# A change to a kernel

A Trainium2 kernel in raw Bass. Each change is traced through the code before it is run; then its result is given, and at the end why.

## The inputs

The reference program's inputs, by name, type and shape:

~~~text
x: float32 [3327, 128]
adj: float32 [3327, 3327]
L0_gnn_weight: float32 [256, 128]
L0_gnn_bias: float32 [128]
L0_ffn_hl_w: float32 [4, 32, 128]
L0_ffn_hl_b: float32 [4, 32]
L0_ffn_wq: float32 [4, 4, 32, 32]
L0_ffn_wk: float32 [4, 32, 32]
L0_ffn_wv: float32 [4, 32, 32]
L0_ffn_gate_w: float32 [4, 4, 128]
L0_ffn_gate_b: float32 [4, 4]
L0_ffn_ln_g: float32 [32]
L0_ffn_ln_b: float32 [32]
L0_ffn_fc1_w: float32 [32, 32]
L0_ffn_fc1_b: float32 [32]
L0_ffn_fc2_w: float32 [32, 32]
L0_ffn_fc2_b: float32 [32]
L0_ffn_fnorm_g: float32 [32]
L0_ffn_fnorm_b: float32 [32]
L0_ffn_fgate_w: float32 [4, 128]
L1_gnn_W1: float32 [128, 16]
L1_gnn_W2: float32 [16, 128, 128]
L1_gnn_b: float32 [16, 128]
L1_ffn_router_w: float32 [32, 128]
L1_ffn_router_b: float32 [32]
L1_ffn_W1: float32 [32, 128, 32]
L1_ffn_b1: float32 [32, 32]
L1_ffn_W2: float32 [32, 32, 128]
L1_ffn_b2: float32 [32, 128]
~~~

## The kernel

This version passes the check below. Parts that the changes do not touch are left out, as marked.

~~~python
from contextlib import ExitStack
import concourse.bass as bass
from concourse import mybir
ALU = mybir.AluOpType
ACT = mybir.ActivationFunctionType
X = mybir.AxisListType.X
F32 = mybir.dt.float32
F32R = mybir.dt.float32r
BF16 = mybir.dt.bfloat16
U32 = mybir.dt.uint32
P = 128
N = 3327
NT = -(-N // P)
NP = NT * P
D = 128
QT = 4
BLK = QT * P
NB = NT // QT
LT = NT - NB * QT
NH, NE, HD = 4, 4, 32
NODE_K = 16
ME, MH = 32, 32
EC = ME * MH // P
PIECES = ((0, 7), (7, 13), (13, 20), (20, 26))
SCORE_SCALE = float(HD) ** 0.5
MASKED = -1e30
# ... lines 27 to 33 stand in the diff
    ("wq", P, NH * P), ("first_rows", P, NE),
)
PACK_POST = (
    ("ident", P, P), ("ones_row", 1, P), ("rep", P, NH * P), ("gate_w", P, NH * NE * NE),
    ("gate_b", P, NH * NE), ("ln_g", P, HD), ("ln_b", P, HD), ("fnorm_g", P, HD), ("fnorm_b", P, HD),
    ("fc1", P, D), ("fc2", P, D), ("fc1_b", 1, D), ("fc2_b", 1, D), ("fgateT", P, NH),
    ("node_w", P, NODE_K), ("node_b", NODE_K, D), ("node_w2", P, NODE_K * D),
)
PACK_MOE = (
    ("ident", P, P), ("ones_row", 1, P), ("routerT", P, ME), ("router_b", 1, ME), ("iota", P, ME),
    ("w1", P, ME * MH), ("b1", P, EC), ("w2", P, EC * D), ("b2", ME, D), ("rep", ME, ME * MH),
)
def pack_width(pack):
    return sum(cols for _, _, cols in pack)
def pack_views(tile, pack):
    views, at = {}, 0
    for name, rows, cols in pack:
        views[name] = tile[0:rows, at:at + cols]
        at += cols
    return views
def wait(eng, sem, value):
    if not isinstance(value, int) or value > 0:
        eng.wait_ge(sem, value)
class Links:
    def __init__(self, eng, sem, start=0, spare=None):
        self.eng, self.sem, self.start, self.n, self.spare = eng, sem, start, 0, spare
    def __call__(self, ins, apart=False):
        self.n += 1
        ins.then_inc(self.sem, 1)
        self.eng.wait_ge(self.sem, self.start + self.n)
        if apart:
            self.apart()
    def apart(self):
        self.eng.memset(self.spare, 0.0)
def layernorm_head(dve, link, src, cen, sq, stat, width, eps, std_asked):
    shape = list(src.shape)
    s0, s1 = stat
    link(dve.tensor_reduce(s0, src, X, ALU.add))
    link(dve.scalar_tensor_tensor(cen, s0.unsqueeze(len(shape) - 1).to_broadcast(shape), -1.0 / width, src, ALU.mult, ALU.add))
    link(dve.tensor_tensor(sq, cen, cen, ALU.mult))
    link(dve.tensor_reduce(s1, sq, X, ALU.add))
    dve.tensor_scalar(s1, s1, 1.0 / width, eps, ALU.mult, ALU.add).then_inc(std_asked, 1)
def layernorm_tail(dve, link, cen, stat, shape):
    s0, s1 = stat
    link(dve.reciprocal(s1, s0))
    return s1.unsqueeze(len(shape) - 1).to_broadcast(shape)
def gnn0_program(nc, x_in, adj_main, adj_last, pack_in, xres, xn, sxT, kst, vals):
    with ExitStack() as ctx:
        sb = lambda name, shape, dt=F32: ctx.enter_context(nc.sbuf_tensor(f"g_{name}", shape, dt))
        ps = lambda name: ctx.enter_context(nc.psum_tensor(f"gp_{name}", [P, 512], F32))
        sem = lambda name: ctx.enter_context(nc.semaphore(f"g_{name}"))
        wp = sb("wp", [P, pack_width(PACK_GNN0)])
        w = pack_views(wp, PACK_GNN0)
        adj = sb("adj", [P, NT, BLK])
        FIRST = ((0, 7), (7, 13), (13, 20), (20, 26))
        cen, sq = sb("cen", [P, 7, D]), sb("sq", [P, 7, D])
        st, spare = sb("st", [P, 2, 7]), sb("spare", [1, 1])
# ... lines 91 to 105 stand in the diff
        def for_blocks(eng, body):
            body(0, QT)
            with eng.Fori(1, NB) as b:
                body(b, QT)
            body(NB, LT)
        @block.sync
        def _(sp):
            sp.dma_start(xres[:], x_in.rearrange("(t p) d -> p t d", p=P)).then_inc(x_landed, 16)
            sp.dma_start(wp[:], pack_in).then_inc(pack_landed, 16)
            def load(b, width, src):
                for i, (k0, k1) in enumerate(PIECES):
                    wait(sp, adj_used, len(PIECES) * (b - 1) + i + 1)
                    sp.dma_start(adj[:, k0:k1, 0:width], src[:, k0:k1, :]).then_inc(adj_landed[i], 16)
            load(0, BLK, adj_main[0])
            with sp.Fori(1, NB) as b:
                load(b, BLK, adj_main[bass.ds(b, 1)].rearrange("o p k m -> (o p) k m"))
            load(NB, LT * P, adj_last)
        @block.vector
        def _(dve):
            link = Links(dve, links)
            dve.wait_ge(x_landed, 16)
            for g, (t0, t1) in enumerate(FIRST):
                n = t1 - t0
                stat = (st[:, 0, 0:n], st[:, 1, 0:n])
                layernorm_head(dve, link, xres[:, t0:t1, :], cen[:, 0:n, :], sq[:, 0:n, :], stat, D, LN_EPS, var_ready)
                dve.wait_ge(std_ready, g + 1)
                rstd = layernorm_tail(dve, link, cen[:], stat, [P, n, D])
                dve.tensor_tensor(xn[:, t0:t1, :], cen[:, 0:n, :], rstd, ALU.mult).then_inc(xn_ready, 1)
                dve.wait_ge(xn_ready, g + 1)
            def body(b, nt):
                link = Links(dve, links, STARTS + b * LINKS)
                xb = xres[:, bass.ds(b * QT, nt), :]
                width = nt * P
                dve.wait_ge(h_ready, b + 1)
                dve.scalar_tensor_tensor(xb, ps_h[:, 0:width].rearrange("p (t d) -> p t d", d=D), 0.0, xb,
                                         ALU.max, ALU.add).then_inc(x_updated, 1)
                dve.wait_ge(x_updated, b + 1)
                dve.memset(spare[:], 0.0)
                stat = (st[:, 0, 0:nt], st[:, 1, 0:nt])
                layernorm_head(dve, link, xb, cen[:, 0:nt, :], sq[:, 0:nt, :], stat, D, LN_EPS, var_ready)
                dve.wait_ge(std_ready, len(FIRST) + b + 1)
                rstd = layernorm_tail(dve, link, cen[:], stat, [P, nt, D])
# ... lines 148 to 155 stand in the diff
        def _(act):
            for g, (t0, t1) in enumerate(FIRST):
                act.wait_ge(var_ready, g + 1)
                act.activation(st[:, 0, 0:t1 - t0], st[:, 1, 0:t1 - t0], ACT.Sqrt).then_inc(std_ready, 1)
            def sums(b, nt):
                width = nt * P
                act.wait_ge(adj_used, len(PIECES) * (b + 1))
                wait(act, h_ready, b)
                act.copy(near[:, 0:width], ps_near[:, 0:width]).then_inc(near_copied, 1)
                act.wait_ge(xn_turned, b + 1)
                act.copy(xnT[:, 0:width], ps_v[:, 0:width]).then_inc(xnT_copied, 1)
            def keys(b, nt):
                width = nt * P
                act.wait_ge(var_ready, len(FIRST) + b + 1)
                act.activation(st[:, 0, 0:nt], st[:, 1, 0:nt], ACT.Sqrt).then_inc(std_ready, 1)
                act.wait_ge(row_turned, b + 1)
                act.copy(hT[:, 0:width], ps_turn[:, 0:width]).then_inc(hT_ready, 1)
                act.wait_ge(sx_summed, b + 1)
# ... lines 174 to 183 stand in the diff
            sums(0, QT)
            with act.Fori(1, NB) as b:
                keys(b - 1, QT)
                sums(b, QT)
            keys(NB - 1, QT)
            sums(NB, LT)
# ... lines 190 to 195 stand in the diff
                pool.tensor_copy(xnb[:, 0:nt, :], xn[:, bass.ds(b * QT, nt), :]).then_inc(xn_staged, 1)
            for_blocks(pool, stage)
        @block.tensor
        def _(pe):
            pe.wait_ge(pack_landed, 16)
            def piece(b, nt, i):
                k0, k1 = PIECES[i]
                pe.wait_ge(adj_landed[i], 16 * (b + 1))
                pe.wait_ge(xn_ready, i + 1)
                if i == 0:
                    wait(pe, near_copied, b)
                for k in range(k0, k1):
                    last = pe.matmul(ps_near[:, 0:nt * P], xn[:, k, :], adj[:, k, 0:nt * P],
                                     start=(k == 0), stop=(k == NT - 1))
                last.then_inc(adj_used, 1)
            def turn_xn(b, nt):
                pe.wait_ge(xn_staged, b + 1)
                wait(pe, v_ready, b)
                for j in range(nt):
                    last = pe.matmul(ps_v[:, j * P:(j + 1) * P], xnb[:, j, :], w["ident"], start=True, stop=True)
                last.then_inc(xn_turned, 1)
            def layer(b, nt):
                pe.wait_ge(near_copied, b + 1)
                pe.wait_ge(xnT_copied, b + 1)
                wait(pe, sx_ready, 2 * b)
                for j in range(nt):
                    cols = slice(j * P, (j + 1) * P)
                    pe.matmul(ps_h[:, cols], xnT[:, cols], w["w_self"], start=True, stop=False)
                    pe.matmul(ps_h[:, cols], near[:, cols], w["w_near"], start=False, stop=False)
                    last = pe.matmul(ps_h[:, cols], w["ones_row"], w["bias"], start=False, stop=True)
                last.then_inc(h_ready, 1)
            def turn_row(b, nt):
                pe.wait_ge(row_ready, b + 1)
                for j in range(nt):
                    last = pe.matmul(ps_turn[:, j * P:(j + 1) * P], h[:, j, :], w["ident"], start=True, stop=True)
                last.then_inc(row_turned, 1)
            def project(b, nt):
                pe.wait_ge(hT_ready, b + 1)
                pe.wait_ge(x_updated, b + 1)
                pe.matmul(ps_h[:, 0:nt * P], w["hl_wT"], hT[:, 0:nt * P], start=True, stop=True).then_inc(sx_summed, 1)
# ... lines 236 to 244 stand in the diff
                last.then_inc(v_summed, 1)
            def sums_beside(b, nt, b0, nt0):
                piece(b, nt, 0)
                turn_row(b0, nt0)
                piece(b, nt, 1)
                project(b0, nt0)
                piece(b, nt, 2)
                keys(b0, nt0)
                piece(b, nt, 3)
                turn_xn(b, nt)
                layer(b, nt)
            for i in range(len(PIECES)):
                piece(0, QT, i)
            turn_xn(0, QT)
            layer(0, QT)
            with pe.Fori(1, NB) as b:
                sums_beside(b, QT, b - 1, QT)
            sums_beside(NB, LT, NB - 1, QT)
            turn_row(NB, LT)
            project(NB, LT)
            keys(NB, LT)
def attention_program(nc, pack_in, sxT, kst, vals, rsum, o_scratch, prefetch):
    with ExitStack() as ctx:
        sb = lambda name, shape, dt=F32: ctx.enter_context(nc.sbuf_tensor(f"a_{name}", shape, dt))
        sem = lambda name: ctx.enter_context(nc.semaphore(f"a_{name}"))
        wp = sb("wp", [P, pack_width(PACK_ATT)])
        w = pack_views(wp, PACK_ATT)
        ident16, mask_rows, mask_cols = (sb(n, [P, P], BF16) for n in ("ident16", "mask_rows16", "mask_cols16"))
        kstat, vstat = sb("kstat", [P, BLK], F32R), sb("vstat", [P, QT, HD])
        qst = [sb(f"qst{i}", [P, NE, BLK], F32R) for i in range(2)]
        probs = [sb(f"probs{i}", [P, NE, BLK]) for i in range(QT)]
        pair_sum = [sb(f"pair_sum{i}", [P, NE, BLK]) for i in range(2)]
        m, m_chunk, m2 = sb("m", [P, 16]), sb("m_chunk", [P, 16]), sb("m2", [P, 16, 2])
        spare, zeros = sb("spare", [1, 1]), sb("zeros", [P, BLK], BF16)
        nothing = sb("nothing", [P, 1])
        o_tile, l_tile = [sb(f"o_tile{i}", [P, BLK]) for i in range(2)], sb("l_tile", [P, BLK])
        ps_slot = [ctx.enter_context(nc.psum_tensor(f"ap_slot{i}", [P, 512], F32)) for i in range(2)]
        ps_score = [ctx.enter_context(nc.psum_tensor(f"ap_score{i}", [P, 2, 512], F32)) for i in range(2)]
        ps_o = ctx.enter_context(nc.psum_tensor("ap_o", [P, 512], F32))
        ps_l = ctx.enter_context(nc.psum_tensor("ap_l", [P, 512], F32))
        pack_landed, masks_ready, m_cleared = sem("pack_landed"), sem("masks_ready"), sem("m_cleared")
        slot_ready, slot_free, q_high_ready, chunk_merged, max_half, max_split = (
            sem(x) for x in ("slot_ready", "slot_free", "q_high_ready", "chunk_merged", "max_half", "max_split"))
        keys_staged, vals_staged, scores_ready, probs_ready, o_summed = (
            sem(x) for x in ("keys_staged", "vals_staged", "scores_ready", "probs_ready", "o_summed"))
        pair_added, l_summed = ([sem(f"{x}{i}") for i in range(2)] for x in ("pair_added", "l_summed"))
        shifted, q_repeated = sem("shifted"), sem("q_repeated")
        pair_cleared = sem("pair_cleared")
        o_copied, l_copied, o_stored = sem("o_copied"), sem("l_copied"), [sem(f"o_stored{i}") for i in range(2)]
        block = ctx.enter_context(nc.Block())
        def keys_before(b, nt, n):
            return 8 * b * (b + 1) + n * (QT * b + nt)
        def chunks_before(b, n):
            return 2 * b * (b + 1) + n * (b + 1)
        def diagonal_groups(nt):
            groups = []
            for j in range(nt):
                together = BLK // P // (j + 1)
                groups += [(j, e, together) for e in range(0, NE, together)]
            return groups
        def first_slot(b):
            diagonal = len(diagonal_groups(QT))
            if first(b):
                return Slot(diagonal + 3, (diagonal + 3) % 2)
            last = diagonal - len(diagonal_groups(LT)) + (QT - LT) * NE * NB if isinstance(b, int) and b == NB else 0
            return Slot(2 + diagonal + 32 * b * b + (4 * diagonal - 4) * b - last, diagonal % 2)
        class Slot:
            def __init__(self, at, odd):
                self.at, self.odd = at, odd
            def take(self):
                at, odd = self.at, self.odd
                self.at, self.odd = at + 1, 1 - odd
                return at, ps_slot[odd]
            def jump(self, at):
                self.at = at
        def first(b):
            return isinstance(b, int) and b == 0
        def following(b, nt, next_nt, n, far=1):
            if n + far < NH:
                return b, nt, n + far
# ... lines 325 to 336 left out
        def _(sp):
            sp.dma_start(wp[:], pack_in).then_inc(pack_landed, 16)
            prefetch(sp)
            def body(b, nt, next_nt):
                for n in range(NH):
                    sp.wait_ge(o_copied, NH * b + n + 1)
                    sp.dma_start(o_scratch[bass.ds(b, 1), :, n, 0:nt * P].rearrange("o p s -> (o p) s"),
# ... lines 344 to 373 left out
        def _(act):
            def stage_keys(n, first_tile, tiles, keys):
                wait(act, scores_ready, 2 * keys)
                act.copy(kstat[:, 0:tiles * P], kst[:, n, bass.ds(first_tile * P, tiles * P)]).then_inc(keys_staged, 1)
            def stage_values(n, first_tile, tiles, keys):
                wait(act, o_summed, keys)
                act.copy(vstat[:, 0:tiles, :], vals[:, bass.ds(first_tile, tiles), n * HD:(n + 1) * HD])\
                    .then_inc(vals_staged, 1)
            def queries(unit, slot):
# ... lines 383 to 385 left out
                for e in range(NE):
                    act.activation(qst[n % 2][0:HD, e, 0:nt * P], to[e * HD:(e + 1) * HD, 0:nt * P], ACT.Copy,
                                   scale=SCORE_SCALE).then_inc(q_high_ready, 1)
                act.wait_ge(q_high_ready, NE * (NH * b + n + 1))
                act.copy(qst[n % 2][HD:2 * HD, :, 0:nt * P], qst[n % 2][0:HD, :, 0:nt * P]).then_inc(q_repeated, 1)
            def copy_sums(unit):
                b, nt, n = unit
                act.wait_ge(l_summed[1], chunks_before(b, n + 1))
                act.copy(l_tile[:, 0:nt * P], ps_l[:, 0:nt * P]).then_inc(l_copied, 1)
            def chunk(n, first_tile, tiles, keys, chunk_at, diagonal, width, before):
                stage_values(n, first_tile, tiles, keys)
                for i in range(tiles):
                    wait(act, pair_added[i // 2], chunk_at)
                    for p in range(2):
                        act.wait_ge(scores_ready, 2 * (keys + i) + p + 1)
                        cols = slice(i * P if diagonal else 0, width)
# ... lines 402 to 405 left out
            def body(b, nt, next_nt):
                slot = first_slot(b)
                width = nt * P
                for n in range(NH):
# ... lines 410 to 428 left out
                    act.copy(o_tile[n % 2][:, 0:width], ps_o[:, 0:width]).then_inc(o_copied, 1)
# ... lines 430 to 441 left out
        def _(dve):
            dve.memset(m[:], 0.0).then_inc(m_cleared, 1)
            dve.memset(nothing[:], 0.0).then_inc(masks_ready, 1)
            dve.memset(zeros[:], 0.0).then_inc(masks_ready, 1)
# ... lines 446 to 450 left out
            def queries(unit, at, frees):
                b, nt, n = unit
                for e in range(NE):
                    if e == 0:
                        dve.wait_ge(q_high_ready, NE * (NH * b + n + 1))
                    last = dve.scalar_tensor_tensor(qst[n % 2][2 * HD:3 * HD, e, 0:nt * P], at[e * HD:(e + 1) * HD, 0:nt * P],
                                                    SCORE_SCALE, qst[n % 2][0:HD, e, 0:nt * P].bitcast(F32),
                                                    ALU.mult, ALU.subtract)
# ... lines 459 to 471 left out
            def chunk_maxima(unit, slot, c):
                b, nt, n = unit
                dve.wait_ge(chunk_merged, 2 * b * (b - 1) + n * b + 1 + c)
                maxima(slot, m_chunk, [(j, e, 1) for j in range(nt) for e in range(NE)], BLK)
                dve.wait_ge(slot_free, slot.at)
                dve.tensor_tensor(m[:], m[:], m_chunk[:], ALU.max).then_inc(chunk_merged, 1)
            def shift(unit, slot, far):
# ... lines 479 to 483 left out
                dve.scalar_tensor_tensor(m2[:, :, 1], m[:], -1.0, m2[:, :, 0], ALU.mult, ALU.subtract)\
# ... lines 485 to 488 left out
                shape = [HD, 2, nt, P]
                for pair in (slice(0, 2), slice(2, 4)):
                    rows = qst[n % 2][3 * HD:, pair, 0:nt * P].rearrange("r e (j s) -> r e j s", s=P)
                    mine = w["sel"][3 * HD:].rearrange("r (e j) -> r e j", j=QT)[:, pair, 0:nt].unsqueeze(3).to_broadcast(shape)
                    dve.tensor_tensor(rows, at[3 * HD:, 0:P].unsqueeze(1).unsqueeze(1).to_broadcast(shape), mine,
# ... lines 494 to 499 left out
            def invert_sums(unit, slot):
# ... lines 501 to 505 left out
                dve.reciprocal(rsum[:, bass.ds(b * QT, nt), n * NE:(n + 1) * NE],
# ... lines 507 to 539 left out
        def _(pe):
            pe.wait_ge(pack_landed, 16)
            pe.wait_ge(masks_ready, 5)
            def queries(unit, slot):
# ... lines 544 to 546 left out
                pe.matmul(to[:, 0:nt * P], w["wq"][:, n * P:(n + 1) * P], sxT[:, bass.ds(b * BLK, nt * P)],
                          start=True, stop=True).then_inc(slot_ready, 1)
            def for_max(unit, slot, j, first_e, together, c):
# ... lines 550 to 553 left out
                width = (j + 1) * P if diagonal else BLK
                for i in range(together):
                    at = i * width
                    last = pe.matmul(to[:, at:at + width], qst[n % 2][0:3 * HD, first_e + i, j * P:(j + 1) * P],
                                     kst[0:3 * HD, n, bass.ds((b if diagonal else c) * BLK, width)], start=True, stop=True)
# ... lines 559 to 571 left out
            def outputs(keys, i, cols, start):
                pe.wait_ge(probs_ready, 2 * (keys + i) + 2)
                for e in range(NE):
                    last = pe.matmul(ps_o[e * HD:(e + 1) * HD, cols], vstat[:, i, :], probs[i][:, e, cols],
                                     start=start, stop=True, skip_group_check=True)
                last.then_inc(o_summed, 1)
            def sums(g, chunks, unit):
# ... lines 579 to 582 left out
                for e in range(NE):
                    last = pe.matmul(ps_l[e * HD:(e + 1) * HD, 0:nt * P], w["ones32"], pair_sum[g][:, e, 0:nt * P],
                                     start=False, stop=True, skip_group_check=True)
                last.then_inc(l_summed[g], 1)
            def zero_sums():
                pe.matmul(ps_l[:], zeros[:, 0:P], zeros[:], start=True, stop=True, skip_group_check=True)
# ... lines 589 to 597 left out
            def chunk(unit, slot, ahead, maxima, before, keys, chunk_at, tiles, diagonal, queries_at=None):
                b, nt, n = unit
                width = nt * P
                cols = [slice(i * P if diagonal else 0, width) for i in range(tiles)]
# ... lines 602 to 653 left out
            def turn_max(unit, slot):
# ... lines 655 to 658 left out
                pe.matmul(to[3 * HD:, 0:P], m2[:].rearrange("p g h -> p (g h)"), w["ident"], start=True, stop=True)\
# ... lines 660 to 700 left out
def post_program(nc, pack_landed, wp, o_scratch, xres, sxT, rsum, z, nb, prefetch):
    with ExitStack() as ctx:
        sb = lambda name, shape, dt=F32: ctx.enter_context(nc.sbuf_tensor(f"p_{name}", shape, dt))
        ps = lambda name: ctx.enter_context(nc.psum_tensor(f"pp_{name}", [P, 512], F32))
        sem = lambda name: ctx.enter_context(nc.semaphore(f"p_{name}"))
        w = pack_views(wp, PACK_POST)
        o_in, onT = sb("o_in", [P, NH, BLK]), sb("onT", [P, NH, BLK])
        sxb, turnT, hT, nodeT = sb("sxb", [P, BLK]), sb("turnT", [P, BLK]), sb("hT", [P, BLK]), sb("nodeT", [NODE_K, BLK])
        h, cen, sq = (sb(n, [P, QT, D]) for n in ("h", "cen", "sq"))
        fh, fcen, fsq, relu, nz, row = (sb(n, [P, QT, D]) for n in ("fh", "fcen", "fsq", "relu", "nz", "row"))
# ... lines 711 to 714 left out
        prod, zprod = sb("prod", [P, QT, 512]), [sb(f"zprod{i}", [P, NODE_K * D]) for i in range(2)]
        node, spare = sb("node", [P, QT, NODE_K]), sb("spare", [1, 1])
        bank, ps_turn, ps_out, ps_z = [ps(f"bank{i}") for i in range(4)], ps("turn"), ps("out"), [ps(f"z{i}") for i in range(2)]
        links, flinks, z_links = sem("links"), sem("flinks"), sem("z_links")
        (o_landed, sx_staged, sx_spread, masked, gates_ready, gates_read, outs_ready, out0_mixed, sx_turned,
         exp_asked, exp_ready, fexp_asked, fexp_ready, var_ready, std_ready, fvar_ready, fstd_ready, mixed,
         row_ready, turned, turn_copied, fc_ready, fgate_ready, node_ready, nodeT_ready,
         node_copied, nb_ready, nb_copied, z_ready, z_scaled, z_summed) = (sem(x) for x in (
# ... lines 723 to 728 left out
        def row_view(tile, nt):
            return tile[:, 0:nt * P].rearrange("p (t d) -> p t d", d=D)
        def heads_view(tile, nt):
            return tile[:, 0:nt, :].rearrange("p t (n d) -> p (t n) d", d=HD)
# ... lines 733 to 744 left out
        def _(sp):
            def step(mix, ffn, zsum, ahead):
                if ahead:
                    b, nt = ahead
                    wait(sp, masked, NH * b)
                    sp.dma_start(o_in[:, :, 0:nt * P], o_scratch[bass.ds(b, 1), :, :, 0:nt * P].rearrange("o p n s -> (o p) n s"))\
# ... lines 751 to 754 left out
        def _(pool):
            def sum_z(b, nt):
                for j in range(nt):
# ... lines 758 to 760 left out
                    width = NODE_K * D // 2
                    while width > D:
                        link(pool.tensor_tensor(terms[:, 0:width], terms[:, 0:width], terms[:, width:2 * width], ALU.add))
                        width //= 2
                    pool.tensor_tensor(z[:, bass.ds(b * QT + j, 1), :].rearrange("p o f -> p (o f)"),
                                       terms[:, 0:D], terms[:, D:2 * D], ALU.add).then_inc(z_summed, 1)
# ... lines 767 to 770 left out
        def _(act):
            def scale_z(zsum, first, last):
# ... lines 773 to 775 left out
                for s in range(first, min(last, 4 * nt)):
# ... lines 777 to 780 left out
                    for i in range(4):
                        k = 4 * q + i
                        last_one = act.activation(zprod[j % 2][:, k * D:(k + 1) * D], ps_z[q % 2][:, i * D:(i + 1) * D],
                                                  ACT.Identity, scale=node[:, j, k:k + 1])
# ... lines 785 to 788 left out
            def turn(ffn, i, to):
                b, nt = ffn
                act.wait_ge(turned, 4 * b + i)
                act.copy(to[:, 0:nt * P], ps_turn[:, 0:nt * P]).then_inc(turn_copied, 1)
# ... lines 793 to 795 left out
            def step(mix, ffn, zsum, ahead):
                if zsum:
# ... lines 798 to 800 left out
                    act.copy(nodeT[:, 0:znt * P], ps_out[0:NODE_K, 0:znt * P]).then_inc(nodeT_ready, 1)
                if ffn:
                    turn(ffn, 1, turnT)
                if zsum:
                    act.wait_ge(nb_ready, zb + 1)
                    act.copy(nb[:, bass.ds(zb * QT, znt), :], row_view(ps_out, znt)).then_inc(nb_copied, 1)
# ... lines 807 to 815 left out
                if ahead:
                    ab, ant = ahead
                    wait(act, sx_turned, ab)
                    act.copy(sxb[:, 0:ant * P], sxT[:, bass.ds(ab * BLK, ant * P)]).then_inc(sx_staged, 1)
# ... lines 820 to 837 left out
        def _(dve):
            dve.wait_ge(pack_landed, 16)
            def softmax_top(link, g, top, total, read, asked):
# ... lines 841 to 843 left out
                dve.tensor_tensor(g, g, top.unsqueeze(2).to_broadcast(shape), ALU.subtract).then_inc(asked, 1)
# ... lines 845 to 857 left out
            class Mix:
                def __init__(self, b, nt):
# ... lines 860 to 862 left out
                    self.rs = rsum[:, bass.ds(b * QT, nt), :].rearrange("p t (n e) -> p (t n) e", e=NE)
# ... lines 864 to 888 left out
                def mix(self):
                    b, nt, link = self.b, self.nt, self.link
                    dve.wait_ge(outs_ready, b + 1)
                    for j in range(nt):
                        shape = [P, NH * NE, HD]
                        gs = gate[:, j * NH:(j + 1) * NH, :].rearrange("p n e -> p (n e)").unsqueeze(2).to_broadcast(shape)
                        last = dve.tensor_tensor(prod[:, j, :].rearrange("p (g d) -> p g d", d=HD),
                                                 bank[j][:].rearrange("p (g d) -> p g d", d=HD), gs, ALU.mult)
# ... lines 897 to 900 left out
                    link(dve.tensor_reduce(self.hv, prod[:, 0:nt, :].rearrange("p t (n e d) -> p (t n) d e", e=NE, d=HD),
                                           X, ALU.add))
                def layernorm_asked(self):
# ... lines 904 to 907 left out
                    layernorm_head(dve, link, self.hv, heads_view(cen, nt), heads_view(sq, nt), self.stat, HD,
# ... lines 909 to 917 left out
            class FeedForward:
                def __init__(self, b, nt):
# ... lines 920 to 925 left out
                    self.xb = xres[:, bass.ds(b * QT, nt), :]
# ... lines 927 to 931 left out
                def layernorm_asked(self):
# ... lines 933 to 936 left out
                    layernorm_head(dve, link, self.hv, heads_view(fcen, nt), heads_view(fsq, nt), self.stat, HD,
# ... lines 938 to 946 left out
                def update(self):
# ... lines 948 to 950 left out
                    fg = self.g.rearrange("p t n -> p (t n)").unsqueeze(2).to_broadcast([P, self.groups, HD])
                    link(dve.tensor_tensor(heads_view(fcen, nt), self.hv, fg, ALU.mult))
                    link(dve.tensor_tensor(self.xb, self.xb, fcen[:, 0:nt, :], ALU.add), apart=True)
                    layernorm_head(dve, link, self.xb, fcen[:, 0:nt, :], fsq[:, 0:nt, :], self.row_stat, D, LN_EPS, fvar_ready)
                def row(self):
                    dve.wait_ge(fstd_ready, 2 * self.b + 2)
                    layernorm_rest(self.link, row[:, 0:self.nt, :], fcen[:, 0:self.nt, :], self.row_stat).then_inc(row_ready, 1)
# ... lines 958 to 962 left out
            def step(mix, ffn, zsum, ahead):
# ... lines 964 to 983 left out
                if f:
                    f.gates()
                    f.update()
                    f.row()
# ... lines 988 to 991 left out
        def _(pe):
# ... lines 993 to 1009 left out
            def spread_sx(b, nt):
                pe.wait_ge(sx_staged, b + 1)
                wait(pe, mixed, b)
                for n in range(NH):
                    pe.matmul(bank[n][:, 0:nt * P], w["rep"][:, n * P:(n + 1) * P], sxb[:, 0:nt * P],
# ... lines 1015 to 1030 left out
            def turn_sx(b, nt):
                pe.wait_ge(out0_mixed, b + 1)
                for j in range(nt):
                    last = pe.matmul(bank[0][:, j * P:(j + 1) * P], sxb[:, j * P:(j + 1) * P], w["ident"],
                                     start=True, stop=True)
                last.then_inc(sx_turned, 1)
            def fc(b, nt, layer):
# ... lines 1038 to 1040 left out
                for j in range(nt):
                    cols = slice(j * P, (j + 1) * P)
# ... lines 1043 to 1058 left out
            def node_bias(b, nt):
                pe.wait_ge(nodeT_ready, b + 1)
                for j in range(nt):
                    cols = slice(j * P, (j + 1) * P)
                    last = pe.matmul(ps_out[:, cols], nodeT[:, cols], w["node_b"], start=True, stop=True)
                last.then_inc(nb_ready, 1)
            def step(mix, ffn, zsum, ahead):
                if zsum:
                    turn(*zsum, 4, row)
# ... lines 1068 to 1101 left out
def moe_program(nc, adj_main, adj_last, pack_landed, adj_landed, wp, adj, out, xres, z, nb):
    with ExitStack() as ctx:
        sb = lambda name, shape, dt=F32: ctx.enter_context(nc.sbuf_tensor(f"m_{name}", shape, dt))
        ps = lambda name: ctx.enter_context(nc.psum_tensor(f"mp_{name}", [P, 512], F32))
        sem = lambda name: ctx.enter_context(nc.semaphore(f"m_{name}"))
        w = pack_views(wp, PACK_MOE)
        near, hT, ohT = sb("near", [P, BLK]), sb("hT", [P, BLK]), sb("ohT", [ME, BLK])
        ohT16, rep16 = sb("ohT16", [ME, BLK], BF16), sb("rep16", [ME, ME * MH], BF16)
        x3, h, cen, sq, out_tile = (sb(n, [P, QT, D]) for n in ("x3", "h", "cen", "sq", "out"))
# ... lines 1111 to 1113 left out
        hid, hsel = sb("hid", [P, EC, BLK]), sb("hsel", [P, EC, BLK])
        ps_near, ps_turn, ps_logits, ps_out = ps("near"), ps("turn"), ps("logits"), ps("out")
        ps_hid, ps_sel = [ps(f"hid{i}") for i in range(2)], [ps(f"sel{i}") for i in range(2)]
        (adj_used, near_copied, near_turned, links, var_ready, std_ready, h_ready, h_turned, hT_ready,
         logits_ready, logits_read, onehot_ready, onehot_turned, ohT_ready, rep_ready, hid_ready, hid_relu,
         sel_ready, hid_chosen, out_ready, out_added, out_stored) = (sem(n) for n in (
# ... lines 1120 to 1134 left out
        def _(sp):
            def step(products, choice, final):
                if products and not (isinstance(products[0], int) and products[0] == 0):
                    b, nt = products
                    src = adj_last if isinstance(b, int) and b == NB else (
                        adj_main[bass.ds(b, 1)].rearrange("o p k m -> (o p) k m"))
# ... lines 1141 to 1143 left out
                if final:
                    b, nt = final
                    sp.wait_ge(out_added, b + 1)
                    sp.dma_start(out.rearrange("(t p) d -> p t d", p=P)[:, bass.ds(b * QT, nt), :],
# ... lines 1148 to 1151 left out
        def _(dve):
            dve.wait_ge(pack_landed, 16)
            dve.tensor_copy(rep16[:], w["rep"]).then_inc(rep_ready, 1)
            def choose(b, nt):
                link = Links(dve, links, b * LINKS, spare[:])
                tiles = slice(0, nt)
                rows = bass.ds(b * QT, nt)
                stat = (st[:, 0, tiles], st[:, 1, tiles])
                shape = [P, nt, D]
                dve.wait_ge(near_turned, b + 1)
                link(dve.tensor_tensor(x3[:, tiles, :], ps_turn[:, 0:nt * D].rearrange("p (t d) -> p t d", d=D),
                                       nb[:, rows, :], ALU.add))
                link(dve.scalar_tensor_tensor(x3[:, tiles, :], x3[:, tiles, :], 0.0, xres[:, rows, :],
                                              ALU.max, ALU.add))
                layernorm_head(dve, link, x3[:, tiles, :], cen[:, tiles, :], sq[:, tiles, :], stat, D, LN_EPS, var_ready)
# ... lines 1167 to 1191 left out
            def finish(b, nt):
                dve.wait_ge(out_ready, b + 1)
                wait(dve, out_stored, 16 * b)
                dve.scalar_tensor_tensor(out_tile[:, 0:nt, :], ps_out[:, 0:nt * D].rearrange("p (t d) -> p t d", d=D),
# ... lines 1196 to 1204 left out
        def _(act):
            def step(products, choice, final):
                if choice:
# ... lines 1208 to 1212 left out
                    act.copy(hT[:, 0:width], ps_turn[:, 0:width]).then_inc(hT_ready, 1)
                    for c in range(EC):
                        act.wait_ge(hid_ready, b * EC + c + 1)
                        act.activation(hid[:, c, 0:width], ps_hid[c % 2][:, 0:width], ACT.Relu,
                                       bias=w["b1"][:, c:c + 1]).then_inc(hid_relu, 1)
                    act.wait_ge(onehot_turned, b + 1)
                    act.copy(ohT16[:, 0:width], ps_turn[0:ME, 0:width]).then_inc(ohT_ready, 1)
                    act.copy(ohT[:, 0:width], ps_turn[0:ME, 0:width]).then_inc(ohT_ready, 1)
                if products:
                    b, nt = products
                    act.wait_ge(adj_used, len(PIECES) * (b + 1))
                    act.copy(near[:, 0:nt * P], ps_near[:, 0:nt * P]).then_inc(near_copied, 1)
# ... lines 1225 to 1227 left out
        def _(pe):
            pe.wait_ge(pack_landed, 16)
            pe.wait_ge(rep_ready, 1)
            def columns(nt):
                return [slice(j * P, (j + 1) * P) for j in range(nt)]
# ... lines 1233 to 1265 left out
            def expert_out(b, nt):
# ... lines 1267 to 1269 left out
                for cols in columns(nt):
                    for c in range(EC):
                        pe.matmul(ps_out[:, cols], hsel[:, c, cols], w["w2"][:, c * D:(c + 1) * D], start=(c == 0), stop=False)
                    last = pe.matmul(ps_out[:, cols], ohT[:, cols], w["b2"], start=False, stop=True)
                last.then_inc(out_ready, 1)
            def adj_products(products, first, last):
                if not products:
                    return
                b, nt = products
                for i, (k0, k1) in enumerate(PIECES):
                    for k in range(max(k0, first), min(k1, last)):
                        if k == k0:
                            pe.wait_ge(adj_landed[i], 16 * (b + 1))
                        if k == 0:
                            wait(pe, near_copied, b)
                        ins = pe.matmul(ps_near[:, 0:nt * P], z[:, k, :], adj[:, k, 0:nt * P],
                                        start=(k == 0), stop=(k == NT - 1))
                        if k == k1 - 1:
                            ins.then_inc(adj_used, 1)
            def step(products, choice, final):
                if final:
                    expert_out(*final)
                if not choice:
                    adj_products(products, 0, NT)
                    return
                near_rows(*choice)
                adj_products(products, 0, 8)
                turn_h(*choice)
                adj_products(products, 8, 10)
                route(*choice)
                for c in range(EC):
                    hidden(*choice, c)
                    if c > 0:
                        adj_products(products, 9 + c, 10 + c)
                turn_choice(*choice)
                adj_products(products, 17, 19)
                for c in range(EC):
                    select(*choice, c)
                    if c > 0:
                        adj_products(products, 17 + c + 1, 17 + c + 2)
                adj_products(products, 26, NT)
            run(pe, step)
def model_program(nc, x_in, adj_main, adj_last, pack_gnn0, pack_att, pack_post, pack_moe, o_scratch, out):
    with ExitStack() as ctx:
        rows = lambda ctx, name, width=D: ctx.enter_context(nc.sbuf_tensor(name, [P, NT, width], F32))
        pack = lambda ctx, name, columns: ctx.enter_context(nc.sbuf_tensor(name, [P, pack_width(columns)], F32))
        sem = lambda name: ctx.enter_context(nc.semaphore(name))
        post_landed, moe_landed = sem("pack_post_landed"), sem("pack_moe_landed")
        adj_landed = [sem(f"moe_adj_landed{i}") for i in range(len(PIECES))]
        xres = rows(ctx, "xres")
        z = rows(ctx, "z")
        nb = rows(ctx, "nb")
        sxT = ctx.enter_context(nc.sbuf_tensor("sxT", [P, NP], F32))
        rsum = rows(ctx, "rsum", NH * NE)
        wp_post = pack(ctx, "wp_post", PACK_POST)
        with ExitStack() as inner:
            kst = inner.enter_context(nc.sbuf_tensor("kst", [P, NH, NP], F32R))
            gnn0_program(nc, x_in, adj_main, adj_last, pack_gnn0, xres, z, sxT, kst, nb)
            attention_program(nc, pack_att, sxT, kst, nb, rsum, o_scratch,
                              lambda eng: eng.dma_start(wp_post[:], pack_post).then_inc(post_landed, 16))
        wp_moe = pack(ctx, "wp_moe", PACK_MOE)
        adj = ctx.enter_context(nc.sbuf_tensor("moe_adj", [P, NT, BLK], F32))
        def load_first(eng):
            eng.dma_start(wp_moe[:], pack_moe).then_inc(moe_landed, 16)
            for (k0, k1), landed in zip(PIECES, adj_landed):
                eng.dma_start(adj[:, k0:k1, :], adj_main[0][:, k0:k1, :]).then_inc(landed, 16)
        post_program(nc, post_landed, wp_post, o_scratch, xres, sxT, rsum, z, nb, load_first)
        moe_program(nc, adj_main, adj_last, moe_landed, adj_landed, wp_moe, adj, out, xres, z, nb)
def pack_weights(np, pack, arrays):
    packed, at = np.zeros((P, pack_width(pack)), np.float32), 0
    for name, rows, cols in pack:
        packed[0:rows, at:at + cols] = arrays[name]
        at += cols
    return packed
def kernel(**inputs):
    import numpy as np
    import concourse.bacc as bacc
    from concourse.bass_utils import run_bass_kernel_spmd
    a = {name: np.asarray(value) for name, value in inputs.items()}
    f = lambda name: a["L0_ffn_" + name]
    x = np.zeros((NP, D), np.float32)
    x[:N] = a["x"]
    adjT = np.zeros((NP, NP), np.float32)
    adjT[:N, :N] = a["adj"].T
    adjT = adjT.reshape(NT, P, NP).transpose(1, 0, 2)
# ... lines 1355 to 1361 stand in the diff
    gate_w = np.zeros((P, NH, NE, NE), np.float32)
# ... lines 1363 to 1371 stand in the diff
        for e in range(NE):
            wq[rows, n, e] = f("wq")[n, e].T
            gate_w[e * HD:(e + 1) * HD, n, :, e] = f("gate_w")[n][:, e * HD:(e + 1) * HD].T
            rep[rows, n, e, :] = np.eye(HD, dtype=np.float32)
    ident = np.eye(P, dtype=np.float32)
    after = np.triu(np.ones((P, P), np.float32), 1) * np.float32(MASKED)
# ... lines 1378 to 1393 stand in the diff
    pack_post = pack_weights(np, PACK_POST, dict(
        ident=ident, ones_row=ones_row, rep=rep.reshape(P, -1), gate_w=gate_w.reshape(P, -1), gate_b=spread(f("gate_b")),
        ln_g=spread(f("ln_g")), ln_b=spread(f("ln_b")), fnorm_g=spread(f("fnorm_g")), fnorm_b=spread(f("fnorm_b")),
        fc1=fc1, fc2=fc2, fc1_b=np.tile(f("fc1_b"), NH).reshape(1, D), fc2_b=np.tile(f("fc2_b"), NH).reshape(1, D),
        fgateT=f("fgate_w").T, node_w=a["L1_gnn_W1"], node_b=a["L1_gnn_b"],
        node_w2=a["L1_gnn_W2"].transpose(1, 0, 2).reshape(P, -1)))
    pack_moe = pack_weights(np, PACK_MOE, dict(
        ident=ident, ones_row=ones_row, routerT=a["L1_ffn_router_w"].T, router_b=a["L1_ffn_router_b"].reshape(1, ME),
        iota=spread(np.arange(ME, dtype=np.float32)), w1=a["L1_ffn_W1"].transpose(1, 0, 2).reshape(P, -1),
        b1=a["L1_ffn_b1"].reshape(EC, P).T, w2=a["L1_ffn_W2"].reshape(EC, P, D).transpose(1, 0, 2).reshape(P, -1),
        b2=a["L1_ffn_b2"], rep=np.repeat(np.eye(ME, dtype=np.float32), MH, axis=1)))
    arrays = dict(x_in=x, adj_main=adj_main, adj_last=adj_last, pack_gnn0=pack_gnn0, pack_att=pack_att,
                  pack_post=pack_post, pack_moe=pack_moe)
    nc = bacc.Bacc("TRN2", target_bir_lowering=False, num_devices=1)
    args = {name: nc.dram_tensor(name, v.shape, F32, kind="ExternalInput").ap() for name, v in arrays.items()}
    args["out"] = nc.dram_tensor("out", (NP, D), F32, kind="ExternalOutput").ap()
    o_scratch = nc.dram_tensor("o_scratch", (NB + 1, P, NH, BLK), F32, kind="Internal").ap()
    model_program(nc, o_scratch=o_scratch, **args)
    result = run_bass_kernel_spmd(nc, [arrays], core_ids=[0]).results[0]["out"]
    return result[:N]
~~~

## The check

Each version is built for the chip and then run in the instruction-level simulator with its race detector on. The run must end, and the outputs must be finite and agree with the reference within bounds. A version can fail by a data race, a semaphore race, a deadlock, NaN or inf, wrong values, a read of memory that it has not written, or a refusal by the build. The simulator fills memory that was never written with NaN and refuses most reads of bytes that still belong to an earlier tile.

## Change 1, to the kernel above

~~~diff
--- before.py
+++ after.py
@@ -27,7 +27,7 @@
 LN_EPS, HEAD_LN_EPS = 1e-5, 1e-8
 PACK_GNN0 = (
     ("ident", P, P), ("w_self", P, D), ("w_near", P, D), ("bias", 1, D), ("ones_row", 1, P),
-    ("ones_rows", P, 1), ("hl_wT", P, D), ("hl_b", P, 1), ("wk", P, NH * P), ("wv", P, D),
+    ("hl_wT", P, D), ("hl_b", P, 1), ("wk", P, D), ("wv", P, D),
 )
 PACK_ATT = (
     ("ident", P, P), ("mask_rows", P, P), ("mask_cols", P, P), ("sel", P, 16), ("ones32", P, 32),
@@ -91,15 +91,15 @@
         near, xnT, hT, sxb = sb("near", [P, BLK]), sb("xnT", [P, BLK]), sb("hT", [P, BLK]), sb("sxb", [P, BLK])
         xnb, h = sb("xnb", [P, QT, D]), sb("h", [P, QT, D])
         ps_near, ps_turn, ps_h, ps_v = ps("near"), ps("turn"), ps("h"), ps("v")
-        ps_k = [ps(f"k{n}") for n in range(NH)]
+        ps_k = ps("k")
         x_landed, pack_landed = sem("x_landed"), sem("pack_landed")
         adj_landed = [sem(f"adj_landed{i}") for i in range(len(PIECES))]
         (adj_used, links, var_ready, std_ready, xn_ready, xn_staged, near_copied, xn_turned, xnT_copied, h_ready,
          x_updated, row_ready, row_turned, hT_ready, sx_summed, sx_ready, k_summed, k_high_ready, k_ready,
-         v_summed, v_ready) = (sem(x) for x in (
+         v_summed, v_ready, ones_laid) = (sem(x) for x in (
             "adj_used", "links", "var_ready", "std_ready", "xn_ready", "xn_staged", "near_copied", "xn_turned",
             "xnT_copied", "h_ready", "x_updated", "row_ready", "row_turned", "hT_ready", "sx_summed", "sx_ready",
-            "k_summed", "k_high_ready", "k_ready", "v_summed", "v_ready"))
+            "k_summed", "k_high_ready", "k_ready", "v_summed", "v_ready", "ones_laid"))
         LINKS = 5
         STARTS = 5 * len(FIRST)
         block = ctx.enter_context(nc.Block())
@@ -148,8 +148,9 @@
                 dve.tensor_tensor(h[:, 0:nt, :], cen[:, 0:nt, :], rstd, ALU.mult).then_inc(row_ready, 1)
                 for n in range(NH):
                     dve.wait_ge(k_high_ready, NH * b + n + 1)
-                    low = kst[32:64, n, bass.ds(b * BLK, width)]
-                    dve.tensor_tensor(low, ps_k[n][32:64, 0:width], low.bitcast(F32), ALU.subtract).then_inc(k_ready, 1)
+                    block_cols = bass.ds(b * BLK, width)
+                    dve.tensor_tensor(kst[HD:2 * HD, n, block_cols], ps_k[n * HD:(n + 1) * HD, 0:width],
+                                      kst[0:HD, n, block_cols].bitcast(F32), ALU.subtract).then_inc(k_ready, 1)
                 assert link.n == LINKS, link.n
             for_blocks(dve, body)
         @block.scalar
@@ -174,10 +175,11 @@
                 act.activation(sxb[:, 0:width], ps_h[:, 0:width], ACT.Identity, bias=w["hl_b"]).then_inc(sx_ready, 1)
                 act.wait_ge(sx_ready, 2 * b + 1)
                 act.copy(sxT[:, bass.ds(b * BLK, width)], sxb[:, 0:width]).then_inc(sx_ready, 1)
+                act.wait_ge(k_summed, b + 1)
                 for n in range(NH):
-                    act.wait_ge(k_summed, NH * b + n + 1)
-                    act.activation(kst[:, n, bass.ds(b * BLK, width)], ps_k[n][:, 0:width], ACT.Identity,
-                                   bias=w["ones_rows"]).then_inc(k_high_ready, 1)
+                    for row in (0, 2 * HD):
+                        last = act.copy(kst[row:row + HD, n, bass.ds(b * BLK, width)], ps_k[n * HD:(n + 1) * HD, 0:width])
+                    last.then_inc(k_high_ready, 1)
                 act.wait_ge(v_summed, b + 1)
                 act.copy(vals[:, bass.ds(b * QT, nt), :], ps_v[:, 0:width].rearrange("p (t d) -> p t d", d=D))\
                     .then_inc(v_ready, 1)
@@ -190,6 +192,8 @@
             keys(NB, LT)
         @block.gpsimd
         def _(pool):
+            pool.memset(kst[3 * HD:, :, :].bitcast(mybir.dt.float32), 1.0).then_inc(ones_laid, 1)
+            pool.wait_ge(ones_laid, 1)
             def stage(b, nt):
                 pool.wait_ge(xn_ready, len(FIRST))
                 wait(pool, xn_turned, b)
@@ -236,9 +240,7 @@
             def keys(b, nt):
                 pe.wait_ge(sx_ready, 2 * b + 1)
                 wait(pe, k_ready, NH * b)
-                for n in range(NH):
-                    pe.matmul(ps_k[n][:, 0:nt * P], w["wk"][:, n * P:(n + 1) * P], sxb[:, 0:nt * P],
-                              start=True, stop=True).then_inc(k_summed, 1)
+                pe.matmul(ps_k[:, 0:nt * P], w["wk"], sxb[:, 0:nt * P], start=True, stop=True).then_inc(k_summed, 1)
                 for j in range(nt):
                     cols = slice(j * P, (j + 1) * P)
                     last = pe.matmul(ps_v[:, cols], sxb[:, cols], w["wv"], start=True, stop=True)
@@ -1355,7 +1357,7 @@
     adj_main = np.ascontiguousarray(
         adjT[:, :, :NB * BLK].reshape(P, NT, NB, BLK).transpose(2, 0, 1, 3))
     adj_last = np.ascontiguousarray(adjT[:, :, NB * BLK:])
-    wk = np.zeros((P, NH, P), np.float32)
+    wk = np.zeros((P, NH * HD), np.float32)
     wq = np.zeros((P, NH, NE, HD), np.float32)
     wv = np.zeros((P, NH * HD), np.float32)
     rep = np.zeros((P, NH, NE, HD), np.float32)
@@ -1363,9 +1365,7 @@
     fc1, fc2 = np.zeros((P, D), np.float32), np.zeros((P, D), np.float32)
     for n in range(NH):
         rows = slice(n * HD, (n + 1) * HD)
-        for part in range(3):
-            cols = slice(part * HD, (part + 1) * HD)
-            wk[rows, n, cols] = f("wk")[n].T
+        wk[rows, rows] = f("wk")[n].T
         wv[rows, rows] = f("wv")[n].T
         fc1[rows, rows] = f("fc1_w").T
         fc2[rows, rows] = f("fc2_w").T
@@ -1378,16 +1378,14 @@
     sel = np.zeros((P, 16), np.float32)
     sel[96:] = np.repeat(np.eye(16, dtype=np.float32), 2, axis=0)
     ones_row = np.ones((1, P), np.float32)
-    ones_rows = np.zeros((P, 1), np.float32)
-    ones_rows[96:] = 1.0
     first_row = np.zeros((P, 1), np.float32)
     first_row[::HD] = 1.0
     spread = lambda v: np.broadcast_to(v.reshape(1, -1), (P, v.size))
     weight = a["L0_gnn_weight"]
     pack_gnn0 = pack_weights(np, PACK_GNN0, dict(
         ident=ident, w_self=weight[:D], w_near=weight[D:], bias=a["L0_gnn_bias"].reshape(1, D), ones_row=ones_row,
-        ones_rows=ones_rows, hl_wT=f("hl_w").reshape(NH * HD, D).T, hl_b=f("hl_b").reshape(P, 1),
-        wk=wk.reshape(P, -1), wv=wv))
+        hl_wT=f("hl_w").reshape(NH * HD, D).T, hl_b=f("hl_b").reshape(P, 1),
+        wk=wk, wv=wv))
     pack_att = pack_weights(np, PACK_ATT, dict(
         ident=ident, mask_rows=after, mask_cols=after.T, sel=sel, ones32=np.ones((P, 32), np.float32),
         wq=wq.reshape(P, -1), first_rows=np.repeat(np.eye(NE, dtype=np.float32), HD, axis=0) * first_row))
~~~

### Trace

1. The hunks, in order.
- `PACK_GNN0`: drops `ones_rows`; `wk` shrinks from `NH * P` to `D` columns.
- PSUM and semaphores: four `ps_k` banks become one, `ps("k")`; new semaphore `ones_laid`.
- DVE body: the low part goes to `kst[HD:2*HD]` from `ps_k[n*HD:(n+1)*HD]` and `kst[0:HD]`.
- ACT keys: one wait on `k_summed`, then two copies per head into `kst` rows 0 and 64; `k_high_ready` rides on the second.
- Pool: `memset` of `kst[3*HD:]` to 1.0 through an F32 view, then a wait on `ones_laid`.
- PE keys: one matmul per block; one `k_summed` per block.
- Host: `wk` becomes block-diagonal [128, 128]; `ones_rows` goes.

2. Packing and names. `pack_weights` assigns `arrays["wk"]` of shape (128, 128) into 128 columns, which fits. `ones_rows` leaves the pack, the dict and the host code together, and its only printed use, the ACT bias, also goes. The `w["hl_b"]` view moves left by one column in both pack and views because both walk the same tuple. PSUM falls from eight banks to five.

3. Does the single matmul give the same keys? The stationary operand is `w["wk"]`, 128 by 128, and the moving operand is `sxb[:, 0:nt*P]`, at most 512 columns, one full F32 bank. Output row n*32+d sums `wk[r, n*32+d] * sxb[r, s]`. `wk[rows, rows] = f("wk")[n].T` leaves only rows r of head n non-zero. That is the value which each of the three copies held before. For head 2 it lies in rows 64 to 95, which is what `ps_k[n * HD:(n + 1) * HD, 0:width]` reads at n=2.

4. Is the layout of `kst` kept? Before, ACT wrote rounded keys to rows 0 to 95 and 0+1 to rows 96 to 127, and DVE replaced rows 32 to 63 with exact minus rounded. Now rows 0 to 31 and 64 to 95 are the same rounded F32R copies, rows 32 to 63 get `ps_k` minus `kst[0:HD].bitcast(F32)`, and rows 96 to 127 hold 1.0. The columns covered are six blocks of 512 and a last of 256, 3328 in all, equal to `NP`. The memset spans all `NH * NP` columns. Nothing read later is left unwritten, and the values match.

5. Operand legality. DVE has one PSUM input and one SBUF input, within the limit of one PSUM tensor input. The quadrant hang in the Trainium skill's VectorE page needs two SBUF tensor inputs starting in different quadrants; here there is only one SBUF input, so this instruction cannot be the first of such a pair. Starts are 0, 32, 64 and 96. Attention's printed lines already move values from `to[e * HD:...]` into `qst[...][0:HD]`, the same kind of partition shift on ACT. The Pool memset is to SBUF only.

6. The memset writes an F32 view of an F32R tensor; could a matmul operand then count as unrounded? The direct matmul use printed is `kst[0:3 * HD, n, ...]`, which stops short of row 96. The full 128 rows go through `act.copy(kstat[:, 0:tiles * P], kst[:, n, ...])`, which writes F32R. So ones reach the array through an ACT F32R write on the printed lines, and 1.0 needs no rounding. A check made over the whole tensor cannot be excluded, because the Trainium skill does not say; a small risk remains.

7. Semaphore counts. Block 0: PE waits `sx_ready` ≥ 1, `k_ready` wait skipped, one matmul, `k_summed`=1. ACT waits 1, makes eight copies, `k_high_ready` reaches 4. DVE waits 1, 2, 3, 4 and brings `k_ready` to 4. Block 3: PE waits `k_ready` ≥ 12, `k_summed`=4, ACT waits 4, DVE waits 13 to 16. Block 6: PE waits 24, `k_summed`=7, ACT waits 7, DVE waits 25 to 28. All targets are reached, with a single incrementing engine on each semaphore. No leftover per-head wait on `k_summed` remains in the ACT loop.

8. Is the first ACT copy (row 0) finished when DVE reads `kst[0:HD]`? The increment sits on the second copy. The skill's PSUM page says the ScalarE queue is strict FIFO, and updates attached to an engine instruction fire on its completion. The issue order alone would not settle this, but the printed program already relies on the same form: four activations fill `zprod` with one `last_one`. Strict FIFO execution of two like-sized copies supports the order; a small residue stays.

9. The shared bank. After head 0, DVE reads `ps_k[0:32]` while ACT reads `ps_k[32:64]` for head 1. Before, these were separate banks. Is that a collision? The skill's PSUM page puts the conflict at bank by 32-partition quadrant, with different quadrants of one bank measured clean, reads included. Head n on DVE waits `NH * b + n + 1`, thus both ACT copies of quadrant n are done, and ACT never returns to that quadrant within the block. ACT is always in a higher quadrant than the one DVE reads, so the pair is disjoint.

10. PE writing `ps_k` in block b+1. It touches all four quadrants, after `wait(pe, k_ready, NH * b)`, where `NH * b` means every DVE subtraction of earlier blocks. Each of these followed its ACT copies, so both readers are finished. The start=True matmul clears only `ps_k`'s own bank.

11. The memset's order against readers. Pool waits on `ones_laid` before `stage`, so the first `xn_staged` follows the landed memset. PE's `turn_xn(0, QT)` waits `xn_staged` ≥ 1, and ACT waits `xn_turned` ≥ 1 before its first `xnT` copy. Hence ACT's later `kstat` copy is ordered by this chain, even without a barrier between blocks. Rows 96 to 127 are no longer written by ACT or DVE, so no second writer exists. The wait also cannot deadlock: the memset depends on nothing. It merely delays the first `xn_staged`.

12. Weighing. Counts, coverage and values hold. Ranked by weight, the residues are a whole-tensor F32R producer check in the build, a bank-wide view of step 9's reads, then step 8's completion order. None follows from a printed line. The riskiest new access is DVE reading quadrant n of `ps_k` while ACT reads quadrant n+1, closed by `dve.wait_ge(k_high_ready, NH * b + n + 1)` with the quadrant rule. The forecast is that the version passes.

Verdict before the run: it passes the check (chance of passing: 86 in 100).

### Result

The version passed the check.

## Why change 1 passed

A near version failed with a data race:

~~~text
RaceCondition: Serialization hazard (Pool instruction with Q7 core 0 writing SBUF partitions 96-111 then Pool instruction with Q7 core 6 writing SBUF partitions 96-111): the earlier instruction is Pool instruction #5 and engine Pool is only synchronized with Pool instructions through #4 when the current instruction issues; two Q7 cores both reading, or both writing, the same 16 SBUF partitions at the same time can corrupt data and hang the Pool engine (seen on trn2 hardware). Make the Pool engine wait for the earlier instruction's completion before it issues the current one.
Earlier instruction:
[cut]
~~~

From that version to this one:

~~~diff
--- before.py
+++ after.py
@@ -97,8 +97,8 @@
         (adj_used, links, var_ready, std_ready, xn_ready, xn_staged, near_copied, xn_turned, xnT_copied, h_ready,
          x_updated, row_ready, row_turned, hT_ready, sx_summed, sx_ready, k_summed, k_high_ready, k_ready,
-         v_summed, v_ready) = (sem(x) for x in (
+         v_summed, v_ready, ones_laid) = (sem(x) for x in (
             "adj_used", "links", "var_ready", "std_ready", "xn_ready", "xn_staged", "near_copied", "xn_turned",
             "xnT_copied", "h_ready", "x_updated", "row_ready", "row_turned", "hT_ready", "sx_summed", "sx_ready",
-            "k_summed", "k_high_ready", "k_ready", "v_summed", "v_ready"))
+            "k_summed", "k_high_ready", "k_ready", "v_summed", "v_ready", "ones_laid"))
         LINKS = 5
         STARTS = 5 * len(FIRST)
@@ -193,5 +193,6 @@
         @block.gpsimd
         def _(pool):
-            pool.memset(kst[3 * HD:, :, :].bitcast(mybir.dt.float32), 1.0)
+            pool.memset(kst[3 * HD:, :, :].bitcast(mybir.dt.float32), 1.0).then_inc(ones_laid, 1)
+            pool.wait_ge(ones_laid, 1)
             def stage(b, nt):
                 pool.wait_ge(xn_ready, len(FIRST))
~~~

The easiest place to break is on Pool. `pool.memset(kst[3 * HD:, :, :].bitcast(mybir.dt.float32), 1.0)` starts at partition 96, so Q7 cores counted from the operand's start make core 0 write 96-111. The next Pool compute instruction, `pool.tensor_copy(xnb[:, 0:nt, :], xn[...])`, starts at partition 0, so core 6 (96/16) writes 96-111. The two tensors differ, but the partitions are shared.

The near version's message names exactly that: core 0, then core 6, both writing 96-111, with the earlier one, Pool instruction #5, unsynchronized. The pair is likely the memset and the first staging copy; the message cuts off the instructions.

That version differs only in `.then_inc(ones_laid, 1)`, `pool.wait_ge(ones_laid, 1)` and the semaphore's declaration. `stage` does wait on `xn_ready`, but DVE raises that, so it says nothing of the memset's completion. With the wait, Pool does not issue the copy until the memset has finished.

The deciding rule, two cores on the same 16 partitions, comes from the message. The Trainium skill's GPSIMD page supports the remedy: consecutive Pool instructions are not a barrier between cores. A chip run of either version: not run.

The trace in hindsight. The forecast was right, but step 11, which decided the Pool part, held the right line for a partial reason. It used `pool.wait_ge(ones_laid, 1)` to order the memset before ACT's `kstat` copy, and missed the core overlap on partitions 96-111 between the memset and the `xnb` copy.

False in step 11: "It merely delays the first `xn_staged`". The wait also keeps core 0 of the memset and core 6 of the copy apart, as the near version's race shows.

Step 12 called the `ps_k` quadrant reads the riskiest new access and listed no Pool risk, whereas the near run failed on Pool.

The pass settles for the checker the doubts of steps 6, 8 and 9 (F32 view, one increment after two ACT copies, quadrant reads). For the chip those of steps 6 and 8 stay open; step 9 rests on the measured rule that different quadrants of one bank do not collide.

To carry over. When a change adds a Pool instruction whose operand starts at a nonzero partition, map its Q7 cores from that start and compare with the cores of the other Pool instructions, before and after it, even on different tensors. If different cores both write, or both read, the same 16 partitions, look for a Pool wait on the earlier one's completion.
